# A change to a kernel

A Trainium2 kernel in raw Bass. Each change is traced through the code before it is run; then its result is given, and at the end why.

## The inputs

From the reference program:

~~~python
kernel_name = 'mk_xattn_ffn_d1_seqx_r4_b34ea5'
~~~

The reference program's inputs, by name, type and shape:

~~~text
x: float32 [8, 256, 256]
ctx_1024: float32 [8, 77, 256]
L0_xattn_ln_gamma: float32 [256]
L0_xattn_ln_beta: float32 [256]
L0_xattn_w_q: float32 [256, 1024]
L0_xattn_w_kv: float32 [256, 2048]
L0_xattn_w_out: float32 [1024, 256]
L0_xattn_b_out: float32 [256]
L0_xattn_gate: float32 [1]
L0_ffn_w_gate: int32 [768, 256]
L0_ffn_w_up: int32 [768, 256]
L0_ffn_w_down: int32 [256, 768]
~~~

## The kernel

This version passes the check below. Parts that the changes do not touch are left out, as marked.

~~~python
from contextlib import ExitStack
import concourse.bass as bass
from concourse import mybir
F32 = mybir.dt.float32
F32R = mybir.dt.float32r
I32 = mybir.dt.int32
ACT = mybir.ActivationFunctionType
ALU = mybir.AluOpType
AXIS_X = mybir.AxisListType.X
P = 128
BANK = 512
HEADS = 16
EPS = 1e-5
RSQRT_SEED = 0x5F3759DF
HOISTED = 2
MISC_BANKS = (6, 7, 2)
SCORE_BANKS = (0, 1)
VALUE_BANKS = (3, 4, 5)
LAST_BANKS = (4, 5, 2, 6, 0, 1)
LAST_X1T_BANKS = (0, 3)
LAST_DOWN_BANKS = (3, 7)
# ... lines 22 to 28 stand in the diff
ACT_FIRST = "Ta C0 C1 E2 O0 X XH E3 C2 WO C3 Tb E0 O1 E1 Y1".split()
POOL_FIRST = "P2 Ta X P3 WO B Tb P0 P1 XS2".split()
ACT_FILLS = "Y1".split()
PE_FIRST = "T0 S2 T1 X1T S3 V0 XT G0 G1 T2 G2 G3 S0 T3 G4 G5 V1 S1 D0 O0 O1 D1".split()
DVE_FIRST = "M2 LN Z2 X1 M3 O0 H0 Z3 H1 H2 H3 M0 H4 O1 Z0 H5 M1 Y0 R0 Z1 R1 AG".split()
PE_END = "O0.7 O1.7 G5.7 p0 p1 xa xb wu g0 q0 q1 g1 g2 g3 g4 g5 d0 d1 m0 m1 e0 e1".split()
PE_IN_PIECES = "D0.7 D1.7".split()
ACT_END = ("E3.7 t0.7 t1.7 t2.7 h0.7 C2.7 t3.7 h1.7 C3.7 h2.7 t4.7 h3.7 O1.7 h4.7 xa t5.7 xb h5.7 "
           "t0.8 t1.8 h0.8 t2.8 h1.8 t3.8 h2.8 t4.8 h3.8 t5.8 h4.8 h5.8").split()
DVE_END = ("Z3.7 H0.7 H1.7 H2.7 H3.7 H4.7 O1.7 R0.7 na0 na1 na2 na3 na4 na5 na6 na7 na8 R1.7 nb0 na9 nb1 na10 nb2 na11 nb3 "
           "nb4 nb5 nb6 nb7 nb8 nb9 nb10 nb11 lb xa H5.7 xb H0.8 Y0.7 H1.8 Y1.7 H2.8 H3.8 H4.8 H5.8 Y0.8 Y1.8").split()
POOL_END = "P3.7 h0.7 h1.7 B.7 h2.7 h3.7 h4.7 la h5.7 h0.8 h1.8 h2.8 h3.8 h4.8 h5.8".split()
PE_START = "v0 XT v1 v2 v3 S0 v4 FL S1 v5 v6 v7 v8 v9".split()
ACT_START = "Ta X XH v0 v1 v2 v3 Tb v4 E0 v5 TG E1 v6 v7 v8 v9".split()
DVE_START = "LN B0 B1 B2 BC M0 BR s4 M1 Z0 Z1 s5 s6 s7 BI".split()
POOL_START = "XS F0 F1 F2 VZ Ta X Tb RZ P0 P1".split()
ACT_TS = "0 1 3 5 7 8 10 12 14".split()
T_BANKS_FIRST = (0, 2, 6)
T_BANKS = (4, 2, 6, 0)
STATS_AFTER = "k2 w0 w1 k3 k4 w2 t2 t3".split()
V_BANKS = (4, 5, None, 3, 7, 4, 5, 4, 3, None)
# ... lines 50 to 53 left out
KEYS_WHOLE = 64
QUANT = 1.0 / 127.0
def xattn_ffn_kernel(nc, x, ctx_in, ln_gamma, ln_beta, w_q, w_kv, w_out, b_out, gate,
                     w_gate, w_up, w_down, out):
    B, S, D = x.shape
    K = ctx_in.shape[1]
    INNER = w_q.shape[1]
    DH = INNER // HEADS
    HID = w_gate.shape[0]
    DC = D // P
    NT = S // P
    IC = INNER // P
    FC = HID // P
    HK = HEADS * K
    HG = HEADS // 2
    HB = HG // 2
    CR = B * K
    RC = (CR + P - 1) // P
    HALF = B // 2
    HC = HALF * K
    SCALE = DH ** -0.5
    NU = 2 * NT
    GK = HG * K
    BK = HB * K
    Q = NT * P
    WP = 4
    WK_AT = (0, 1, 2, 4, 6, IC)
    VS = 4
    LN_STEPS = 2 + 9
    X_STEPS = 4 + 12
    HALVES = 2
# ... lines 85 to 95 stand in the diff
    ctx_rows = ctx_in.rearrange("b k d -> (b k) d")
    v_scratch = nc.dram_tensor("v_scratch", (CR, INNER), F32, kind="Internal").ap()
    whole, weights_in, parts_in, before_loop = ExitStack(), ExitStack(), ExitStack(), ExitStack()
    with whole:
        def sem(name):
            return whole.enter_context(nc.semaphore(name))
        def sb(name, shape, dt=F32, where=whole):
            return where.enter_context(nc.sbuf_tensor(name, shape, dt))
        wo_hi = sb("wo_hi", [P, IC, D], F32R)
        wo_lo = sb("wo_lo", [P, IC, D], F32R)
        wv_hi = wo_hi[:].rearrange("p i d -> p (i d)").rearrange("p (c n) -> p c n", c=DC)
        wv_lo = wo_lo[:].rearrange("p i d -> p (i d)").rearrange("p (c n) -> p c n", c=DC)
        ident = sb("ident", [P, P])
# ... lines 109 to 111 left out
        bias = sb("bias", [P, D])
# ... lines 113 to 119 left out
        x_ln = sb("x_ln", [P, NT, D])
        x_hat = sb("x_hat", [P, NT, D])
        with weights_in:
            wv_raw = sb("wv_raw", [P, DC, INNER], where=weights_in)
            with ExitStack() as until_t:
                wqt_hi = sb("wqt_hi", [P, IC, D], F32R, where=until_t)
            wo_raw = sb("wo_raw", [P, IC, D], where=weights_in)
            stats1 = sb("stats1", [P, 2, 6], where=weights_in)
            mv1 = sb("mv1", [P, B * NT, 2], where=weights_in)
            var1 = sb("var1", [P, B * NT], where=weights_in)
            half1 = sb("half1", [P, B * NT], where=weights_in)
            tmp1 = sb("tmp1", [P, B * NT], where=weights_in)
        wg = sb("wg", [P, DC, HID], F32R)
        wu = sb("wu", [P, DC, HID], F32R)
        wd = sb("wd", [P, FC, D], F32R)
        with parts_in:
            ctx_raw = sb("ctx_raw", [P, RC, D], where=parts_in)
            wk_raw = sb("wk_raw", [P, DC, INNER], where=parts_in)
            wk_hi = sb("wk_hi", [P, DC, INNER], F32R, where=parts_in)
            wk_lo = sb("wk_lo", [P, DC, INNER], F32R, where=parts_in)
            wq_raw = sb("wq_raw", [P, DC, INNER], where=parts_in)
        t_all = sb("t_all", [P, DC, B, HK])
        with before_loop:
            wqt_lo = sb("wqt_lo", [P, IC, D], F32R, where=before_loop)
            kt_hi = sb("kt_hi", [P, IC, CR], F32R, where=before_loop)
            kt_lo = sb("kt_lo", [P, IC, CR], F32R, where=before_loop)
            sb("gap", [P, 160 + 2 * IC * D], where=before_loop)
            wg_raw = sb("wg_raw", [P, FC, D], where=before_loop)
            wu_raw = sb("wu_raw", [P, FC, D], where=before_loop)
            wd_raw = sb("wd_raw", [P, DC, HID], where=before_loop)
            ct_hi = sb("ct_hi", [P, DC, CR], F32R, where=before_loop)
            ct_lo = sb("ct_lo", [P, DC, CR], F32R, where=before_loop)
        t_hi = sb("t_hi", [P, DC, HK], F32R)
        t_lo = sb("t_lo", [P, DC, HK], F32R)
        xn = sb("xn", [P, DC, Q])
        xn_hi = sb("xn_hi", [P, DC, Q], F32R)
        xn_lo = sb("xn_lo", [P, DC, Q], F32R)
        probs = sb("probs", [P, NU, GK])
        top = sb("top", [P, NU, HG])
        total = sb("total", [P, NU, HG])
        v_whole = sb("v_whole", [P, 2, HR * DH])
        v_rest = sb("v_rest", [P, 2, HR * DH])
        with ExitStack() as after_t:
            v_out = sb("v_out", [P, VS, INNER], where=after_t)
            x_rooms = sb("x_rooms", [P, 4 * NT, D], where=after_t)
        pt = sb("pt", [P, HR + 1, Q])
        rest = sb("rest", [P, ROOMS, P])
        sb("pt_gap", [P, (HG - HR - 1) * Q - ROOMS * P])
        o_hi = sb("o_hi", [P, IC, Q], F32R)
        o_lo = sb("o_lo", [P, IC, Q], F32R)
        with ExitStack() as raw_read:
            wu_t = sb("wu_t", [P, DC, HID], where=raw_read)
            wd_t = sb("wd_t", [P, FC, D], where=raw_read)
        h_hi = sb("h_hi", [P, FC, Q], F32R)
        h_lo = sb("h_lo", [P, FC, Q], F32R)
        x1_hat = sb("x1_hat", [P, NT, D])
        x2_hi = sb("x2_hi", [P, DC, Q], F32R)
        x2_lo = sb("x2_lo", [P, DC, Q], F32R)
        with ExitStack() as v_made:
            sb("slot", [P, NT, D], where=v_made)
            wg_t = sb("wg_t", [P, DC, HID], where=v_made)
        stream = sb("stream", [P, 2, NT, D])
        tanh_g = sb("tanh_g", [P, 2, Q])
        hid = sb("hid", [P, 2, Q])
        stats = sb("stats", [P, NT, 6])
        mv = sb("mv", [P, NT, 2])
        var_eps = sb("var_eps", [P, NT])
        rstd = sb("rstd", [P, NT])
        tmp = sb("tmp", [P, NT])
        spare = sb("spare", [P, 1])
        ps = whole.enter_context(nc.psum_tensor("ps", [P, 8, BANK], F32))
        ps_p = ps[:, 4:6, :]
        s_in = {n: sem(f"in_{n}") for n in "wq wv wo wg wu wd small".split()}
        s_ctx = [sem("in_ctx_first"), sem("in_ctx_rest")]
        s_wk = [sem(f"in_wk_{i}") for i in range(WP)]
        s_xs = [sem(f"x_for_stats_{i}") for i in range(4)]
        s_vrow = [sem(f"v_rows_{r}_stored") for r in range(RC)]
        s_ident0, s_ident = sem("ident_zeroed"), sem("ident_ready")
        s_job = sem("job_done")
# ... lines 199 to 210 left out
        xln_in, xres_in, v_in, y_out = sem("xln_in"), sem("xres_in"), sem("v_in"), sem("y_out")
        scores_done, pv_done = sem("scores_done"), sem("pv_done")
        pt_done, pt_rest_done = sem("pt_done"), sem("pt_rest_done")
# ... lines 214 to 227 left out
        probs_done, rest_done = sem("probs_whole_done"), sem("probs_rest_done")
        tlo_done, hlo_done = sem("tlo_done"), sem("hlo_done")
        xres_biased, xnlo_done = sem("xres_biased"), sem("xnlo_done")
        shared = [n for n in PE_ORDER if n in ("X1T", "XT", "V0", "V1", "G0", "G1", "G2", "G3", "G4", "G5", "D0", "D1", "O0", "O1")]
        bank = {n: MISC_BANKS[i % len(MISC_BANKS)] for i, n in enumerate(shared)}
        def last_user(b, name):
            at = shared.index(name) - len(MISC_BANKS)
# ... lines 235 to 257 left out
        def wait(eng, s, value):
            if isinstance(value, int) and value <= 0:
                return
            eng.wait_ge(s, value)
# ... lines 262 to 268 left out
        last_v = len(jobs) - 1
# ... lines 270 to 274 left out
        def banks_of(n):
# ... lines 276 to 278 left out
            if j[0] == "k":
                at = 2 * ((j[1] + 1) % 3) if j[1] > 0 else 6
# ... lines 281 to 283 left out
            if j[0] == "t":
                m = n - first_t
                at = T_BANKS_FIRST[m] if m < len(T_BANKS_FIRST) else T_BANKS[m % len(T_BANKS)]
                return [at, at + 1]
            if j[0] == "v":
                at = V_BANKS[n - first_v]
                return [other if at is None else at]
# ... lines 291 to 294 left out
        act_t = {first_t + i for i in range(4 * IC) if str(i % 16) in ACT_TS}
# ... lines 296 to 303 left out
        holder, before = {}, []
# ... lines 305 to 316 left out
        def score_bank(b, u, r):
            return SCORE_BANKS[(2 * NU * b + 2 * u + r) % len(SCORE_BANKS)]
        def last(b):
            return isinstance(b, int) and b == B
        def hid_of(b, f):
            return t_all[:, 0, f, 0:Q] if last(b) else hid[:, f % 2, :]
        def tanh_of(b, f):
            return t_all[:, 1, f, 0:Q] if last(b) else tanh_g[:, f % 2, :]
        def gate_up_psum(b, f):
            if last(b):
                return ps[:, LAST_BANKS[f], :]
            return ps[:, FORMER_GATE_BANK if b == B - 1 and f == FC - 1 else bank[f"G{f}"], :]
        def value_bank(g, j):
            return bank[f"V{g}"] if j == 0 else VALUE_BANKS[j - 1]
        def value_psum(g, i):
            at = bank[f"V{g}"] if i == 0 else VALUE_BANKS[0]
            return ps[:, at:at + (1 if i == 0 else HR - 1), 0:Q]
        def value_chunks(g, i):
            return slice(HR * g, HR * g + 1) if i == 0 else slice(HR * g + 1, HR * (g + 1))
        def tile(t):
            return slice(t * P, (t + 1) * P)
        def down_psum(b, t):
            if last(b):
                return ps[:, LAST_DOWN_BANKS[t], 0:D]
            return ps[:, FORMER_DOWN_BANK if b == B - 1 and t == 0 else bank[f"D{t}"], 0:D]
        def x1t_psum(t):
            return ps[:, LAST_X1T_BANKS[t], 0:DC * P].rearrange("p (c q) -> p c q", c=DC)
        def rows(r):
            return min(P, CR - r * P)
        def psum_of(n):
            j, b = jobs[n], banks_of(n)[0]
            if j[0] == "ctx":
                return ps[:, b, 0:DC * P].rearrange("p (c r) -> p c r", c=DC)[:, :, 0:rows(j[1])]
            if j[0] == "v":
                return ps[0:rows(j[1]), b, :]
            if j[0] == "k":
                return ps[:, b:b + 2, 0:HC]
            if j[0] == "t":
                return ps[:, b:b + 2, 0:HC].rearrange("p e (b k) -> p e b k", k=K)
            return ps[:, b, :].rearrange("p (c r) -> p c r", c=2)
        def v_slot(r):
            return r if r < VS else VS - 2
        def target(n):
# ... lines 360 to 368 left out
            return t_all[:, j[3], j[2] * HALF:(j[2] + 1) * HALF,
                         2 * j[1] * K:2 * (j[1] + 1) * K].rearrange("p b (e k) -> p e b k", e=2)
        def parts(n):
            j = jobs[n]
            if j[0] == "ctx":
                cols = slice(j[1] * P, j[1] * P + rows(j[1]))
                return [(psum_of(n), ct_hi[:, :, cols], ct_lo[:, :, cols])]
# ... lines 376 to 378 left out
            pairs = slice(2 * j[1], 2 * j[1] + 2)
            return [(psum_of(n), wqt_hi[:, pairs, :], wqt_lo[:, pairs, :])]
# ... lines 381 to 428 left out
        block = whole.enter_context(nc.Block())
        @block.sync
        def _(sp):
            def weights_in_place(i):
                if i == 1:
                    sp.wait_ge(s_wol, 1)
                if i == 2:
                    sp.wait_ge(s_ln, 2 * X_STEPS)
                for f in range(FC // 2):
                    evacuated(sp, first_f + i * FC // 2 + f)
                sp.dma_start((wg, wu, wd)[i][:].bitcast(F32), (wg_t, wu_t, wd_t)[i][:]).then_inc(s_wf[i], 16)
            def load_res(b):
                if isinstance(b, int) and b == 0:
                    sp.wait_ge(s_job, last_v + 1)
                if isinstance(b, int) and b == 1:
                    sp.wait_ge(s_wf[0], 16)
                if not (isinstance(b, int) and b < 2):
                    sp.wait_ge(y_out, 16 * (b - 1))
                sp.dma_start(residual_of(b), x_dram[:, b]).then_inc(xres_in, 16)
            def load_ln(n):
                if n < B:
                    sp.wait_ge(xhat_done, NT * n)
                    sp.dma_start(x_ln[:], x_dram[:, n]).then_inc(xln_in, 16)
            def store(b):
                if last(b):
                    for t in range(NT):
                        sp.wait_ge(y_done, NT * (b - 1) + t + 1)
                        sp.dma_start(out_dram[:, b - 1, t], residual_of(b, 1)[:, t]).then_inc(y_out, 16)
                    return
                sp.wait_ge(y_done, NT * b)
                sp.dma_start(out_dram[:, b - 1], residual_of(b, 1)).then_inc(y_out, 16)
            def load_v_whole(n):
                if isinstance(n, int) and n == 1:
                    weights_in_place(0)
                    weights_in_place(1)
                    for s in s_vrow:
                        sp.wait_ge(s, 16)
                if isinstance(n, int) and n == 0:
# ... lines 467 to 488 stand in the diff
            for i in range(WP):
                cols = slice(i * INNER // WP, (i + 1) * INNER // WP)
                sp.dma_start(wk_raw[:, :, cols], w_kv_rows[:, :, cols]).then_inc(s_wk[i], 16)
                if i == 0:
                    sp.dma_start(ctx_raw[:, CTX_FIRST:RC - 1, :], whole_rows[:, CTX_FIRST:RC - 1, :]).then_inc(s_ctx[1], 16)
                    sp.dma_start(ctx_raw[0:rows(RC - 1), RC - 1, :], ctx_rows[(RC - 1) * P:CR, :]).then_inc(s_ctx[1], 16)
            sp.dma_start(wq_raw[:], w_q.rearrange("(c p) n -> p c n", p=P)).then_inc(s_in["wq"], 16)
            def load_room(b):
                sp.dma_start(x_room(b), x_dram[:, b]).then_inc(s_xs[(b - 1) % 4], 16)
            sp.dma_start(x_ln[:], x_dram[:, 0]).then_inc(xln_in, 16)
            for b in range(1, FIRST_X):
                load_room(b)
            sp.dma_start(wv_raw[:], w_kv_rows[:, :, INNER:2 * INNER]).then_inc(s_in["wv"], 16)
            for name, raw, w in (("wg", wg_raw, w_gate), ("wu", wu_raw, w_up), ("wd", wd_raw, w_down)):
                sp.dma_start(raw[:].bitcast(I32), w.rearrange("(r p) n -> p r n", p=P)).then_inc(s_in[name], 16)
            load_room(4)
            sp.dma_start(gamma[:], ln_gamma.rearrange("(c p) -> p c", p=P),
                          allow_slow_non_contiguous=True).then_inc(s_in["small"], 16)
            sp.dma_start(beta[:], ln_beta.rearrange("(c p) -> p c", p=P),
                          allow_slow_non_contiguous=True).then_inc(s_in["small"], 16)
            sp.dma_start(tgate[:], gate.rearrange("(a n) -> a n", a=1).to_broadcast([P, 1])).then_inc(s_in["small"], 16)
            sp.dma_start(bias[:], b_out.rearrange("(a n) -> a n", a=1).to_broadcast([P, D])).then_inc(s_in["small"], 16)
            for b in range(5, B):
# ... lines 512 to 541 stand in the diff
            other_rounds(SP_ORDER, stages)
            body(SP_ORDER, stages, B, now=False, nxt=False)
            sp.wait_ge(y_out, 16 * (B - 1 + NT))
        @block.tensor
        def _(pe):
            mm = nc.tensor.matmul
            def first_keys(o, ws):
                pe.wait_ge(s_wkh, 1)
                for n2 in range(2):
                    cols = slice(n2 * HC, (n2 + 1) * HC)
                    rows_read = (HC - 1) // P if n2 == 0 else RC - 1
                    pe.wait_ge(s_act, by_act[rows_read])
                    for c in range(DC):
                        mm(o[:, n2, :], wk_hi[:, c, ws], ct_hi[:, c, cols], start=c == 0, stop=False)
                    if n2 == 0:
                        pe.wait_ge(s_wkl, 1)
                    for c in range(DC):
                        mm(o[:, n2, :], wk_lo[:, c, ws], ct_hi[:, c, cols], start=False, stop=False)
            def last_of_first_keys(o, ws):
                for n2 in range(2):
                    cols = slice(n2 * HC, (n2 + 1) * HC)
                    pe.wait_ge(s_dve, by_dve[(HC - 1) // P if n2 == 0 else RC - 1])
                    for c in range(DC):
                        ins = mm(o[:, n2, :], wk_hi[:, c, ws], ct_lo[:, c, cols], start=False, stop=c == DC - 1)
                return ins
            def job(n):
# ... lines 568 to 575 left out
                if kind == "ctx":
# ... lines 577 to 579 left out
                    for c in range(DC):
                        ins = nc.tensor.transpose(o[:, c, :], ctx_raw[0:m, j[1], c * P:(c + 1) * P], ident[0:m, 0:m])
                if kind == "k":
                    i = j[1]
                    ws = slice(i * P, (i + 1) * P)
# ... lines 585 to 588 left out
                    for n2 in range(2) if i > 0 else ():
                        cols = slice(n2 * HC, (n2 + 1) * HC)
# ... lines 591 to 596 left out
                if kind == "wq":
                    if j[1] == 0:
                        pe.wait_ge(s_in["wq"], 16)
# ... lines 600 to 604 left out
                if kind == "t":
                    i, half, c = j[1:]
# ... lines 607 to 609 left out
                    cols = slice(half * HC, (half + 1) * HC)
# ... lines 611 to 617 left out
                if kind == "v":
                    if n == first_v:
                        pe.wait_ge(s_wvl, 1)
                    cols = slice(j[2] * BANK, (j[2] + 1) * BANK)
# ... lines 622 to 626 left out
                if kind in ("wg", "wu", "wd"):
                    if j[1] == 0:
                        which = ("wg", "wu", "wd").index(kind)
                        pe.wait_ge(s_float[which], 1)
                        if which > 0:
                            pe.wait_ge(s_large[which - 1], 1)
# ... lines 633 to 642 left out
                ins.then_inc(s_job, 1)
# ... lines 644 to 649 left out
            def transpose_largest():
                pe.wait_ge(s_row, 1)
                pe.wait_ge(xn_done, DC)
                nc.tensor.transpose(ps[0:1, bank["XT"], 0:P], largest_row[:], ident[:]).then_inc(s_rows, 1)
# ... lines 654 to 664 left out
            def scores(b, u):
                g, t = divmod(u, NT)
# ... lines 667 to 670 left out
                qs = slice(t * P, (t + 1) * P)
                for r in range(2):
                    o = ps[:, score_bank(b, u, r), 0:BK]
                    wait(pe, sub_done, 2 * NU * b + 2 * u + r + 1 - len(SCORE_BANKS))
                    cols = slice((g * HG + r * HB) * K, (g * HG + (r + 1) * HB) * K)
                    for c in range(DC):
                        mm(o, xn_hi[:, c, qs], t_hi[:, c, cols], start=c == 0, stop=False)
                    if t == 0 and r == 0:
                        pe.wait_ge(tlo_done, 2 * b + g + 1)
                    for c in range(DC):
                        mm(o, xn_hi[:, c, qs], t_lo[:, c, cols], start=False, stop=False)
                    if u == 0 and r == 0:
                        pe.wait_ge(xnlo_done, b + 1)
                    for c in range(DC):
                        ins = mm(o, xn_lo[:, c, qs], t_hi[:, c, cols], start=False, stop=c == DC - 1)
                    ins.then_inc(scores_done, 1)
            def transpose_probs(b, g, t):
                u = NT * g + t
                pe.wait_ge(probs_done, NU * b + u + 1)
                if isinstance(b, int) and b == 0 and u == 0:
                    for at in (4, 5):
                        evacuated(pe, last_v - V_BANKS[::-1].index(at))
                if t == 0:
                    wait(pe, olo_done, NU * b + 2 * g)
# ... lines 695 to 701 stand in the diff
            def values(b, g):
                pe.wait_ge(pt_copied, NU * b + NT * (g + 1))
                pe.wait_ge(pt_rest_copied, 2 * b + g + 1)
                if g == 0:
                    pe.wait_ge(v_in, 16 * V_LOADS * (b + 1))
# ... lines 707 to 725 stand in the diff
                if isinstance(n, int) and n == 0:
                    evacuated(pe, last_t)
                    evacuated(pe, last_t - 1)
                if isinstance(n, int) and n == 1:
                    pe.wait_ge(s_flag, 1)
                claim(n - 1, "XT")
                for c in range(DC):
                    for t in range(NT):
                        ins = nc.tensor.transpose(ps[:, bank["XT"], c * Q + t * P:c * Q + (t + 1) * P],
                                                  x_hat[:, t, c * P:(c + 1) * P], ident[:])
                ins.then_inc(xt_done, 1)
            def transpose_x1(b):
                pe.wait_ge(x1hat_done, NT * b)
                for c in range(DC):
                    for t in range(NT):
                        ins = nc.tensor.transpose(ps[:, bank["X1T"], c * Q + t * P:c * Q + (t + 1) * P],
                                                  x1_hat[:, t, c * P:(c + 1) * P], ident[:])
                ins.then_inc(x2t_done, 1)
            def transpose_x1_tile(t):
# ... lines 745 to 749 left out
                for c in range(DC):
                    ins = nc.tensor.transpose(x1t_psum(t)[:, c, :], x1_hat[:, t, c * P:(c + 1) * P], ident[:])
                ins.then_inc(x2t_done, 1)
            def whole(ap, general):
                return ap.bitcast(F32) if general else ap
            def gate_up(b, f, general):
# ... lines 756 to 760 left out
                fs = slice(f * P, (f + 1) * P)
                o = gate_up_psum(b, f)
                for w, at in ((wg, 0), (wu, Q)):
                    for x2 in (x2_hi, x2_lo):
                        if f == 0 and at == 0 and x2 is x2_lo:
                            pe.wait_ge(x2lo_done, b)
                        for c in range(DC):
                            ins = mm(o[:, at:at + Q], whole(w[:, c, fs], general), whole(x2[:, c, :], general),
# ... lines 769 to 819 left out
            def project(b, t):
# ... lines 821 to 825 left out
                for i in range(IC):
                    if t == 0 and i % HR < 2:
                        pe.wait_ge(ohi_done, NU * b + 2 * (i // HR) + i % HR + 1)
                    mm(o, o_hi[:, i, ts], wo_hi[:, i, :], start=i == 0, stop=False)
                    mm(o, o_hi[:, i, ts], wo_lo[:, i, :], start=False, stop=False)
                    if t == 0 and i % HR < 2:
                        pe.wait_ge(olo_done, NU * b + 2 * (i // HR) + i % HR + 1)
# ... lines 833 to 870 left out
        def _(act):
            def copy(n):
                act.wait_ge(s_job, n + 1)
# ... lines 874 to 881 left out
            def wk_part(i):
                cols = slice(WK_AT[i] * P, WK_AT[i + 1] * P)
                act.wait_ge(s_wk[WK_AT[i] * WP // IC], 16)
                nc.scalar.copy(wk_hi[:, :, cols], wk_raw[:, :, cols]).then_inc(s_wkh, 1)
            def wout_hi():
                act.wait_ge(s_in["wo"], 16 * 4)
                act.wait_ge(s_job, last_v + 1)
                nc.scalar.copy(wo_hi[:], wo_raw[:]).then_inc(s_woh, 1)
# ... lines 890 to 898 left out
            def tanh_of_gate():
                act.wait_ge(s_in["small"], 64)
                nc.scalar.activation(tgate[:], tgate[:], ACT.Tanh).then_inc(s_tgate, 1)
            def exponentials(b, u):
                act.wait_ge(sub_done, 2 * (NU * b + u + 1))
                nc.scalar.activation(probs[:, u, :], probs[:, u, :], ACT.Exp, scale=SCALE).then_inc(exp_done, 1)
            def copy_pt(b, g, t):
                u = NT * g + t
                act.wait_ge(pt_done, NU * b + u + 1)
                if t == 0:
                    wait(act, pv_done, 2 * b + g)
# ... lines 910 to 913 left out
                nc.scalar.copy(pt[:, 0:HR, t * P:(t + 1) * P],
                               ps_p[:, 0, :].rearrange("k (j q) -> k j q", j=HR)).then_inc(pt_copied, 1)
                if t == NT - 1:
                    act.wait_ge(pt_rest_done, NU * b + u + 1)
                    nc.scalar.copy(pt[:, HR, :], ps_p[:, 1, 0:Q]).then_inc(pt_rest_copied, 1)
            def copy_o(b, g):
                act.wait_ge(pv_done, 2 * b + g + 1)
                for i in range(2):
                    n = 2 * g + i
                    if n == 0:
                        wait(act, proj_done, NT * b)
# ... lines 925 to 929 left out
            def split_t(n, g):
                if isinstance(n, int) and n == 0:
                    act.wait_ge(s_job, last_t + 1)
                    act.wait_ge(s_dve, max(by_dve[m] for m in by_dve if m <= last_t))
                    act.wait_ge(s_act, max(by_act[m] for m in by_act if m <= last_t))
                if not (isinstance(n, int) and n == 0):
                    act.wait_ge(scores_done, 2 * (NU * (n - 1) + NT * (g + 1)))
# ... lines 937 to 939 left out
            def affine_x(n):
                act.wait_ge(xt_done, n + 1)
                if isinstance(n, int) and n == 0:
                    act.wait_ge(s_in["small"], 64)
# ... lines 944 to 946 left out
                for c in range(DC):
                    nc.scalar.activation(xn[:, c, :], ps[:, bank["XT"], c * Q:(c + 1) * Q], ACT.Identity,
                                         scale=gamma[:, c:c + 1], bias=beta[:, c:c + 1]).then_inc(xn_done, 1)
            def split_x(n):
                act.wait_ge(xn_done, DC * (n + 1))
                if not (isinstance(n, int) and n == 0):
                    act.wait_ge(scores_done, 2 * NU * n)
                nc.scalar.copy(xn_hi[:], xn[:]).then_inc(xnhi_done, 1)
            def split_x2(b):
                act.wait_ge(x2t_done, b)
                nc.scalar.copy(x2_hi[:], ps[:, bank["X1T"], :].rearrange("p (c q) -> p c q", c=DC)).then_inc(x2hi_done, 1)
# ... lines 958 to 960 left out
            def tanh(b, f):
# ... lines 962 to 964 left out
                nc.scalar.activation(tanh_of(b, f), gate_up_psum(b, f)[:, 0:Q], ACT.Tanh,
                                     scale=QUANT / 2).then_inc(tanh_done, 1)
# ... lines 967 to 992 left out
        def _(pool):
            nc.gpsimd.memset(ident[:], 0.0).then_inc(s_ident0, 1)
            pool.wait_ge(s_ident0, 1)
            nc.gpsimd.affine_select(out=ident[:], in_=ident[:], compare_op=ALU.not_equal, fill=1.0,
# ... lines 997 to 999 left out
            for i in range(len(WK_AT) - 1):
                cols = slice(WK_AT[i] * P, WK_AT[i + 1] * P)
                pool.wait_ge(s_wkh, i + 1)
                nc.gpsimd.tensor_tensor(wk_lo[:, :, cols], wk_raw[:, :, cols], wk_hi[:, :, cols].bitcast(F32),
                                        ALU.subtract).then_inc(s_wkl, 1)
            pool.wait_ge(s_in["wv"], 16)
# ... lines 1006 to 1014 left out
            def x_scales(first, end):
                pool.wait_ge(consts_set, 3)
                pool.wait_ge(s_aggr, NT * end)
                at = slice(NT * first, NT * end)
                step(nc.gpsimd.tensor_copy(mean1[:, at], mv1[:, at, 0]))
                step(nc.gpsimd.tensor_scalar(var1[:, at], mv1[:, at, 1], 1.0 + EPS, EPS * EPS, ALU.mult, ALU.add))
                rsqrt(step, rstd1[:, at], var1[:, at], half1[:, at], tmp1[:, at])
                assert steps[0] % X_STEPS == 0
            def to_float(i):
                name, raw = (("wg", wg_raw), ("wu", wu_raw), ("wd", wd_raw))[i]
                pool.wait_ge(s_in[name], 16)
                nc.gpsimd.tensor_copy(raw[:], raw[:].bitcast(I32)).then_inc(s_float[i], 1)
            def wout_lo():
                pool.wait_ge(s_woh, 1)
                nc.gpsimd.tensor_tensor(wo_lo[:], wo_raw[:], wo_hi[:].bitcast(F32), ALU.subtract).then_inc(s_wol, 1)
            def zero_rest():
                pool.wait_ge(s_job, last_t + 1)
                nc.gpsimd.memset(v_rest[:], 0.0).then_inc(v_zeroed, 1)
            def zero_ends():
                for row in range(RC):
                    if v_slot(row) < 2:
                        pool.wait_ge(s_vrow[row], 16)
                nc.gpsimd.memset(rest[:], 0.0).then_inc(rest_zeroed, 1)
# ... lines 1038 to 1056 stand in the diff
                nc.gpsimd.tensor_tensor(t_lo[:, :, cols], t_all[:, :, n, cols], t_hi[:, :, cols].bitcast(F32),
                                        ALU.subtract).then_inc(tlo_done, 1)
            def split_xn(n):
                pool.wait_ge(xnhi_done, n + 1)
                nc.gpsimd.tensor_tensor(xn_lo[:], xn[:], xn_hi[:].bitcast(F32), ALU.subtract).then_inc(xnlo_done, 1)
            def split_h(b, f):
                if b == 1 and f == 0:
                    pool.wait_ge(s_wf[2], 16)
                pool.wait_ge(hhi_done, FC * (b - 1) + f + 1)
                nc.gpsimd.tensor_tensor(h_lo[:, f, :], hid_of(b, f), h_hi[:, f, :].bitcast(F32),
                                        ALU.subtract).then_inc(hlo_done, 1)
            def normalise_x1_first_tile():
                pool.wait_ge(x2t_done, B - 1)
                pool.wait_ge(ln_step, LN_STEPS * B)
                nc.gpsimd.tensor_scalar(x1_hat[:, 0, :], residual_of(B, 1)[:, 0, :], mv[:, 0, 0:1], rstd[:, 0:1],
                                        ALU.subtract, ALU.mult).then_inc(last_x1hat, 1)
            def bias_x(b):
# ... lines 1074 to 1076 left out
                nc.gpsimd.tensor_tensor(residual_of(b), residual_of(b), bias[:].unsqueeze(1).to_broadcast([P, NT, D]),
# ... lines 1078 to 1080 left out
            for u in range(NU):
# ... lines 1082 to 1085 left out
            stages["XS"], stages["XS2"] = ("start", x_scales, 0, FIRST_X), ("first", x_scales, FIRST_X, B)
            stages["WO"] = ("first", wout_lo)
# ... lines 1088 to 1095 left out
        def _(dve):
            nc.vector.memset(tanh_g[:, 0, 0:P], 0.0).then_inc(s_warm, 1)
            def copy(n):
                dve.wait_ge(s_job, n + 1)
# ... lines 1100 to 1120 left out
            def gated_bias():
                dve.wait_ge(s_tgate, 1)
                nc.vector.tensor_scalar(bias[:], bias[:], tgate[:, 0:1], None, ALU.mult).then_inc(s_bias, 1)
# ... lines 1124 to 1132 left out
            def exactness():
                dve.wait_ge(s_rows, 1)
                nc.vector.reduce_max(largest_of_all[:], ps[0:1, bank["XT"], 0:P], AXIS_X).then_inc(s_flag, 1)
# ... lines 1136 to 1143 left out
            def maxima(b, u):
                half = 2 * (NU * b + u)
                psum = [ps[:, score_bank(b, u, r), 0:BK].rearrange("p (h k) -> p h k", k=K) for r in range(2)]
                heads = [slice(r * HB, (r + 1) * HB) for r in range(2)]
                for r in range(2):
                    dve.wait_ge(scores_done, half + r + 1)
                    if b > 0:
                        dve.wait_ge(sub_done, half + r + 1 - 2 * NU)
                    nc.vector.reduce_max(top[:, u, heads[r]], psum[r], AXIS_X).then_inc(max_done, 1)
                if b > 0:
                    dve.wait_ge(rest_done, NU * (b - 1) + u + 1)
                for r in range(2):
                    dve.wait_ge(max_done, half + r + 1)
# ... lines 1157 to 1160 left out
            def sums(b, u):
                dve.wait_ge(exp_done, NU * b + u + 1)
                if not (isinstance(b, int) and b == 0):
                    dve.wait_ge(probs_done, NU * (b - 1) + u + 1)
                nc.vector.reduce_sum(total[:, u, :], probs[:, u, :].rearrange("p (h k) -> p h k", k=K),
                                     AXIS_X).then_inc(sum_done, 1)
                dve.wait_ge(sum_done, NU * b + u + 1)
                nc.vector.reciprocal(total[:, u, :], total[:, u, :]).then_inc(rec_done, 1)
            def split_o(b, g):
                for i in range(2):
                    n = 2 * g + i
                    dve.wait_ge(ohi_done, NU * b + n + 1)
                    if n == 0:
                        wait(dve, proj_done, NT * b)
# ... lines 1175 to 1180 left out
            def hidden(b, f):
# ... lines 1182 to 1185 left out
                nc.vector.scalar_tensor_tensor(hid_of(b, f), tanh_of(b, f), 1.0,
                                               gate_up_psum(b, f)[:, 0:Q], ALU.add, ALU.mult).then_inc(gated, 1)
                dve.wait_ge(gated, n + 1)
                nc.vector.tensor_tensor(hid_of(b, f), hid_of(b, f), gate_up_psum(b, f)[:, Q:2 * Q],
                                        ALU.mult).then_inc(hid_done, 1)
            def normalise_x(n):
# ... lines 1192 to 1196 left out
                for t in range(NT):
                    col = NT * n + t
                    at = slice(col, col + 1) if isinstance(n, int) else bass.ds(col, 1)
                    nc.vector.tensor_scalar(x_hat[:, t, :], x_ln[:, t, :], mean1[:, at], rstd1[:, at],
                                            ALU.subtract, ALU.mult).then_inc(xhat_done, 1)
            def result(b, t):
                dve.wait_ge(down_done, NT * (b - 1) + t + 1)
                x1 = residual_of(b, 1)[:, t, :]
                nc.vector.scalar_tensor_tensor(x1, down_psum(b, t), 0.5 * QUANT ** 3, x1, ALU.mult, ALU.add).then_inc(y_done, 1)
            def residual(b, t):
# ... lines 1207 to 1210 left out
                nc.vector.scalar_tensor_tensor(x1, ps[:, bank[f"O{t}"], 0:D], tgate[:, 0:1], x1,
                                               ALU.mult, ALU.add).then_inc(x1_done, 1)
# ... lines 1213 to 1238 left out
            def normalise_x1(b):
                dve.wait_ge(ln_step, LN_STEPS * (b + 1))
                if b == 0:
                    dve.wait_ge(s_job, len(jobs))
                for t in range(NT):
                    nc.vector.tensor_scalar(x1_hat[:, t, :], residual_of(b)[:, t, :], mv[:, t, 0:1], rstd[:, t:t + 1],
                                            ALU.subtract, ALU.mult).then_inc(x1hat_done, 1)
            def scale_step_tile(t, i):
# ... lines 1247 to 1257 left out
                if i == 2:
                    nc.vector.tensor_scalar(rstd[:, col].bitcast(I32), var_eps[:, col].bitcast(I32), -0.5, RSQRT_SEED,
                                            ALU.mult, ALU.add).then_inc(counted, 1)
                elif i % 3 == 0:
                    nc.vector.tensor_tensor(tmp[:, col], rstd[:, col], rstd[:, col], ALU.mult).then_inc(counted, 1)
                elif i % 3 == 1:
                    nc.vector.scalar_tensor_tensor(tmp[:, col], tmp[:, col], -0.5, var_eps[:, col], ALU.mult,
                                                   ALU.mult).then_inc(counted, 1)
                else:
                    nc.vector.scalar_tensor_tensor(rstd[:, col], tmp[:, col], 1.5, rstd[:, col], ALU.add,
                                                   ALU.mult).then_inc(counted, 1)
            def normalise_last_tile():
                dve.wait_ge(last_ln_step, LN_STEPS)
                nc.vector.tensor_scalar(x1_hat[:, 1, :], residual_of(B, 1)[:, 1, :], mv[:, 1, 0:1], rstd[:, 1:2],
                                        ALU.subtract, ALU.mult).then_inc(x1hat_done, 1)
# ... lines 1273 to 1322 left out
~~~

## The check

Each version is built for the chip and then run in the instruction-level simulator with its race detector on. The run must end, and the outputs must be finite and agree with the reference within bounds. A version can fail by a data race, a semaphore race, a deadlock, NaN or inf, wrong values, a read of memory that it has not written, or a refusal by the build. The simulator fills memory that was never written with NaN and refuses most reads of bytes that still belong to an earlier tile.

## Change 1, to the kernel above

~~~diff
--- before.py
+++ after.py
@@ -22,7 +22,7 @@
 FORMER_GATE_BANK = 6
 FORMER_DOWN_BANK = 1
 PE_ORDER = "T0 S2 T1 X1T S3 V0 XT G0 G1 G2 T2 G3 S0 T3 G4 G5 V1 S1 O0 O1 D0 D1".split()
-DVE_ORDER = "LN1 M2 Z2 LN X1 M3 O0 H0 Z3 H1 H2 M0 H3 H4 O1 Z0 H5 M1 R0 Z1 R1 AG Y0 Y1".split()
+DVE_ORDER = "LN1 M2 LN Z2 X1 M3 O0 H0 Z3 H1 H2 H3 M0 H4 O1 Z0 H5 M1 R0 Z1 R1 AG Y0 Y1".split()
 ACT_ORDER = "Ta C0 C1 E2 X1 O0 X t0 XH WO t1 E3 t2 h0 C2 Tb t3 h1 C3 h2 t4 E0 h3 O1 h4 t5 h5 E1".split()
 POOL_ORDER = "P2 Ta X h0 P3 B WO h1 h2 h3 h4 Tb P0 h5 P1 XS2".split()
 SP_ORDER = "RES V LN WD OUT".split()
@@ -85,11 +85,11 @@
     HR = HG // HALVES
     NEW = K - KEYS_WHOLE
     ROOMS = 2
-    NEXT = HALVES * K
     assert KEYS_WHOLE + NEW == K
-    V_LOADS = HALVES + HG
-    REST = P // HR
-    assert HALVES * KEYS_WHOLE == P and 0 < HALVES * NEW <= REST and 1 + len(VALUE_BANKS) == HR
+    V_LOADS = HG + HG
+    PARTS = 2
+    ROWS = KEYS_WHOLE // PARTS
+    assert HR * ROWS == P and 0 < HALVES * NEW <= ROWS and 1 + len(VALUE_BANKS) == HR and HALVES * DH == P
     assert HB * K <= BANK and DC == 2 and NT == 2 and 2 * DH == P and RC == VS + 1 and K <= P
     x_dram = x.rearrange("b (t p) d -> p b t d", p=P)
     out_dram = out.rearrange("b (t p) d -> p b t d", p=P)
@@ -467,22 +467,19 @@
                     sp.wait_ge(v_zeroed, 1)
                 wait(sp, pv_done, 2 * n)
                 v_rows = v_scratch.rearrange("(b k) n -> b k n", k=K)[n]
-                whole_keys = (slice(NEW, K), slice(0, KEYS_WHOLE))
-                for r in range(HALVES):
-                    half = slice(r * KEYS_WHOLE, (r + 1) * KEYS_WHOLE)
-                    sp.dma_start(v_whole[half].rearrange("k g (j d) -> k (g j) d", d=DH),
-                                 v_rows[whole_keys[r]].rearrange("k (h r d) -> k r h d", r=HALVES, d=DH)[:, r]).then_inc(v_in, 16)
-            def load_v_rest(n, r, heads=range(HR)):
+                by_bank = v_rows[0:KEYS_WHOLE].rearrange("(a k) (g c m) -> a c k g m", a=PARTS, g=2, c=HR)
+                for a in range(PARTS):
+                    for c in range(HR):
+                        sp.dma_start(v_whole[c * ROWS:(c + 1) * ROWS, :, a * P:(a + 1) * P], by_bank[a, c]).then_inc(v_in, 16)
+            def load_v_rest(n, *heads):
                 v_rows = v_scratch.rearrange("(b k) n -> b k n", k=K)[n]
-                by_head = v_rows.rearrange("k (g j r d) -> k r j g d", g=2, r=HALVES, d=DH)
-                rest_keys = (slice(0, NEW), slice(KEYS_WHOLE, K))
-                for j in heads:
-                    first, e = j * REST + r * NEW, (r + j) % 2
-                    sp.dma_start(v_rest[first:first + NEW, :, e * DH:(e + 1) * DH], by_head[rest_keys[r], r, j]).then_inc(v_in, 16)
+                by_head = v_rows[KEYS_WHOLE:K].rearrange("k (g h d) -> h k g d", g=2, d=DH)
+                for h in heads:
+                    first, e = h * ROWS // HALVES, h % HALVES
+                    sp.dma_start(v_rest[first:first + NEW, :, e * DH:(e + 1) * DH], by_head[h]).then_inc(v_in, 16)
             def load_v(n):
                 load_v_whole(n)
-                for r in range(HALVES):
-                    load_v_rest(n, r)
+                load_v_rest(n, *range(HG))
             w_kv_rows = w_kv.rearrange("(c p) n -> p c n", p=P)
             whole_rows = ctx_rows[0:(RC - 1) * P, :].rearrange("(r p) d -> p r d", p=P)
             sp.dma_start(ctx_raw[:, 0:CTX_FIRST, :], whole_rows[:, 0:CTX_FIRST, :]).then_inc(s_ctx[0], 16)
@@ -512,30 +509,28 @@
                 sp.wait_ge(s_stat, NT * (b - 3))
                 load_room(b)
             sp.wait_ge(s_job, last_t + 1)
-            out_rows = w_out.rearrange("(i j r d) m -> j r d i m", j=2, r=HALVES, d=DH)
-            wo_pairs = wo_raw.rearrange("p (i j) m -> p j i m", j=2)
+            out_rows = w_out.rearrange("(i p) m -> p i m", p=P)
             def load_wo(*which):
-                for j in which:
-                    for e in range(2):
-                        sp.dma_start(wo_pairs[e * DH:(e + 1) * DH, j], out_rows[j, (e + j) % 2]).then_inc(s_in["wo"], 16)
+                for i in which:
+                    cols = slice(i * HALVES, (i + 1) * HALVES)
+                    sp.dma_start(wo_raw[:, cols, :], out_rows[:, cols, :]).then_inc(s_in["wo"], 16)
             load_ln(1)
-            load_wo(0)
+            load_wo(0, 1, 2)
             for r in range(RC):
                 for n in range(2):
                     evacuated(sp, first_v + 2 * r + n)
                 sp.dma_start(v_scratch[r * P:r * P + rows(r), :],
                              v_out[0:rows(r), v_slot(r), :]).then_inc(s_vrow[r], 16)
                 if r == 0:
-                    load_wo(1)
+                    load_wo(3)
                 if r == 1:
                     sp.wait_ge(s_vrow[0], 16)
                     load_v_whole(0)
-                    load_v_rest(0, 0, range(HR - 1))
+                    load_v_rest(0, 0, 1, 2)
                 if r == 2:
-                    load_v_rest(0, 0, range(HR - 1, HR))
-                    load_v_rest(0, 1, range(HR // 2))
+                    load_v_rest(0, 3, 4, 5)
                 if r == 3:
-                    load_v_rest(0, 1, range(HR // 2, HR))
+                    load_v_rest(0, 6, 7)
             stages = {"RES": ("now", load_res), "LN": ("next", lambda n: load_ln(n + 1)), "WD": ("first", weights_in_place, 2),
                       "OUT": ("ffn", store), "V": ("next", load_v)}
             first_round(SP_ORDER, stages)
@@ -695,7 +690,9 @@
                 else:
                     pe.wait_ge(pt_copied, NU * b + u)
                 for j in range(HR):
-                    ins = nc.tensor.transpose(ps_p[:, 0, j * P:(j + 1) * P], probs[:, u, j * NEXT + NEW:j * NEXT + NEW + P], ident[:])
+                    e, part = divmod(j, PARTS)
+                    keys = probs[:, u, :].rearrange("p (c e k) -> p e c k", e=HALVES, k=K)[:, e, :, part * ROWS:(part + 1) * ROWS]
+                    ins = nc.tensor.transpose(ps_p[:, 0, j * P:(j + 1) * P], keys, ident[:])
                 ins.then_inc(pt_done, 1)
                 pe.wait_ge(rest_done, NU * b + u + 1)
                 nc.tensor.transpose(ps_p[:, 1, t * P:(t + 1) * P], rest[:, (NU * b + u) % ROOMS, :], ident[:]).then_inc(pt_rest_done, 1)
@@ -707,19 +704,18 @@
                 if isinstance(b, int) and b == 0 and g == 0:
                     evacuated(pe, last_v)
                 claim(b, f"V{g}")
-                for turn in range(2):
-                    for r in range(HALVES):
-                        for j in range(HR):
-                            if (j // 2 + j + r) % 2 == turn:
-                                e = (r + j) % 2
-                                half = slice(r * KEYS_WHOLE, (r + 1) * KEYS_WHOLE)
-                                mm(ps[e * DH:(e + 1) * DH, value_bank(g, j), 0:Q],
-                                   v_whole[half, g, j * DH:(j + 1) * DH], pt[half, j, :], start=True, stop=False)
-                for e in range(2):
-                    for j in range(HR):
-                        part = slice(j * REST, j * REST + HALVES * NEW)
-                        ins = mm(ps[e * DH:(e + 1) * DH, value_bank(g, j), 0:Q],
-                                 v_rest[part, g, e * DH:(e + 1) * DH], pt[part, HR, :], start=False, stop=True)
+                def quarter(c):
+                    return slice(c * ROWS, (c + 1) * ROWS)
+                for a in range(PARTS):
+                    for c in range(HR):
+                        for e in range(HALVES):
+                            mm(ps[e * DH:(e + 1) * DH, value_bank(g, c), 0:Q],
+                               v_whole[quarter(c), g, (HALVES * a + e) * DH:(HALVES * a + e + 1) * DH],
+                               pt[quarter(c), PARTS * e + a, :], start=a == 0, stop=False)
+                for c in range(HR):
+                    for e in range(HALVES):
+                        ins = mm(ps[e * DH:(e + 1) * DH, value_bank(g, c), 0:Q],
+                                 v_rest[quarter(c), g, e * DH:(e + 1) * DH], pt[quarter(c), HR, :], start=False, stop=True)
                 ins.then_inc(pv_done, 1)
             def transpose_x(n):
                 pe.wait_ge(xhat_done, NT * (n + 1))
@@ -1038,19 +1034,16 @@
             def normalise(b, u):
                 pool.wait_ge(rec_done, NU * b + u + 1)
                 n = NU * b + u
-                pairs = probs[:, u, :].rearrange("p (j c) -> p j c", c=NEXT)
-                whole = pairs[:, :, NEW:NEW + P].rearrange("p j (r k) -> p j r k", r=HALVES)
-                scale = total[:, u, :].rearrange("p (j r) -> p j r", r=HALVES).unsqueeze(3)
-                nc.gpsimd.tensor_tensor(whole, whole, scale.to_broadcast([P, HR, HALVES, KEYS_WHOLE]),
-                                        ALU.mult).then_inc(probs_done, 1)
+                heads = probs[:, u, :].rearrange("p (h k) -> p h k", k=K)
+                whole = heads[:, :, 0:KEYS_WHOLE]
+                scale = total[:, u, :].unsqueeze(2)
+                nc.gpsimd.tensor_tensor(whole, whole, scale.to_broadcast([P, HG, KEYS_WHOLE]), ALU.mult).then_inc(probs_done, 1)
                 if n == 0:
                     pool.wait_ge(rest_zeroed, 1)
                 wait(pool, pt_rest_done, n + 1 - ROOMS)
-                at = probs[:, u, :]
-                ends = bass.AP(at.tensor, at.offset, [at.ap[0], [NEXT, HR], [NEXT - NEW, HALVES], [1, NEW]])
-                to = rest[:, n % ROOMS, :].rearrange("p (j k) -> p j k", j=HR)[:, :, 0:HALVES * NEW]
-                nc.gpsimd.tensor_tensor(to.rearrange("p j (r k) -> p j r k", r=HALVES), ends,
-                                        scale.to_broadcast([P, HR, HALVES, NEW]), ALU.mult).then_inc(rest_done, 1)
+                to = rest[:, n % ROOMS, :].rearrange("p (h k) -> p h k", h=HG)[:, :, 0:NEW]
+                nc.gpsimd.tensor_tensor(to, heads[:, :, KEYS_WHOLE:K], scale.to_broadcast([P, HG, NEW]),
+                                        ALU.mult).then_inc(rest_done, 1)
             def split_t(n, g):
                 pool.wait_ge(thi_done, 2 * n + g + 1)
                 cols = slice(g * GK, (g + 1) * GK)
~~~

### Trace

1. Hunks in order.
- Constants: `DVE_ORDER` moves LN before Z2 and H3 before M0. `NEXT` and `REST` go; `PARTS`, `ROWS` arrive; `V_LOADS` changes.
- SP: `load_v_whole` and `load_v_rest` re-lay `v_whole` and `v_rest`, counted on `v_in`. `load_wo` re-lays `wo_raw` on `s_in["wo"]`, and the startup calls are redistributed.
- PE: `transpose_probs` takes a strided slice of `probs`; `values` uses 32-row tiles into `value_bank`.
- Pool: `normalise` re-lays the whole part in `probs` and the remainder in `rest`.

2. Sizes. `2 * DH == P` gives DH = 64. HEADS 16 gives INNER 1024, IC 8, HG 8, HB 4, HR 4. D = 256 and Q = 256. ROWS = 64 // 2 = 32, and 4 * 32 = 128 satisfies the assert. HALVES * NEW <= 32 gives NEW <= 16, the same bound as the old REST of 32. K = 77 with B = 8 gives 616 rows and RC = 5, which fits, so NEW = 13 is used below. HALVES * DH = 128 also holds. The two deleted names have no remaining use on a printed line.

3. `load_v_whole`. `by_bank` splits keys as (a k) = 2 x 32 and columns as (g c m) = 2 x 4 x 128. `by_bank[a, c]` is [32, 2, 128]; the target `v_whole[c*32:(c+1)*32, :, a*128:(a+1)*128]` is also [32, 2, 128], inside [P, 2, 256]. For a = 0, 1 and c = 0..3 the eight rectangles tile the buffer exactly. Row 32c + k, column 128a + 64e + d holds key 32a + k of head 8g + 2c + e. Dim 0 alone steps partitions.

4. `load_v_rest`. Head h goes to rows 16h..16h+12 and columns (h % 2) * 64; source `by_head[h]` is [13, 2, 64] and the target matches. h = 0 starts at 0, h = 3 at 48, h = 7 at 112, ending at 124. The zeros beside these blocks come from `memset(v_rest[:], 0.0)`, and the first load follows `sp.wait_ge(v_zeroed, 1)`. Later batches rewrite the same rectangles, so the zeros survive.

5. Does `v_in` count right? Eight plus eight DMAs equal V_LOADS = 16. Startup issues 8 + heads 0,1,2 at r = 1, heads 3,4,5 at r = 2 and 6,7 at r = 3: 16 in all. PE waits 256 * (b+1). Could early completions of batch n+1 fill the count? `wait(sp, pv_done, 2 * n)` holds that batch until the values of all earlier batches completed, which themselves needed the full count. The same wait covers overwriting of both buffers.

6. Memory under the first V loads. Buffer shapes are unchanged, so addresses are too. `v_whole` and `v_rest` lie over the old kt region, read by the t jobs; `zero_rest` waits `s_job, last_t + 1` before signalling `v_zeroed`. The source of batch 0 is rows 0..76, in scratch tile 0, and `sp.wait_ge(s_vrow[0], 16)` precedes the reads. n = 1 waits for every `s_vrow`.

7. `load_wo`. i = 0..3 writes chunk pairs 0-1, 2-3, 4-5, 6-7, [128, 2, 256] each. Four DMAs give 64, which is `16 * 4` in `wout_hi`. Three are now issued before the loop over `r`, where two were before; `wo_raw` reuses `wqt_hi`, an equal size, but `sp.wait_ge(s_job, last_t + 1)` stands before them all. Row p of chunk i is w_out row 128i + p, that is head 2i + e.

8. `normalise`. `heads[:, :, 0:64]` is [P, 8, 64]; `total[:, u, :].unsqueeze(2)` broadcasts to that. The remainder reads columns 64:K, which the first multiply leaves alone, so no double scaling. `rest` becomes 8 blocks of 16 with 13 written; `rest_zeroed` precedes the first write, and `pt_rest_done, n + 1 - ROOMS` guards room reuse. All operands are SBUF, legal for this engine.

9. `transpose_probs`. j = 0 gives e 0, part 0; j = 1 gives e 0, part 1; j = 3 gives e 1, part 1. `keys` is [P, 4, 32], element c*32 + k being head 2c + e, key 32 part + k. The furthest, c = 3, e = 1, key 63, is inside GK. The output is 128 columns of bank 4. Is a two-step free pattern legal for this operand? The total is 128 elements, dim 0 steps one row, and the Trainium skill's SBUF page lets every later dim be an element step along the partition. How the builder's transpose compares a 3-D input with a 2-D output is not printed; this remains a residual doubt, not a demonstrated fault.

10. `values`. The stationary operand is `v_whole[quarter(c), g, (2a+e)*64...]`, [32, 64]; the moving one is `pt[quarter(c), 2e+a, :]`, [32, 256]. Both name head 2c + e, keys 32a..32a+31. Example: c = 3, a = 1, e = 0 reads rows 96..127, columns 128..191 and chunk 1, matching j = 1 of step 9. The remainder uses `pt[quarter(c), 4, :]`: rows 16e..16e+12 of the quarter meet V, the other head's rows meet zeros, and padding is zero times zero. All 32 rows were written.

11. Can PSUM be harmed? Row tile c writes only `value_bank(g, c)`, so different row tiles write different banks; the Trainium skill's PSUM page makes a shared bank between row tiles the hazard. e = 0 and e = 1 occupy quadrants 0-1 and 2-3, so `start=a == 0` in one clears nothing of the other. Each bank sees a = 0 start, a = 1, then stop. Matmuls complete in program order, so `pv_done` on the last covers all. Starts 0, 32, 64, 96 and output starts 0, 64 are legal tile positions.

12. Output layout. Bank c, half e is chunk HR*g + c by `value_chunks`, head 2(4g + c) + e, agreeing with step 7.

13. Can H3 before M0 deadlock? H3 needs G3, t3 and `hid[:, 1]` free of h1. PE has `T2 G3 S0`, so G3 precedes S0 and does not need M0. S0's score banks need M3, ahead of H0. G3's bank is G0's, released by H0. ACT has `C2 Tb t3 h1`, all before E0; C2 needs T2, which needs P2 and Z2, early. Pool reaches h1 after P3, which needs Z3, also early. The cycle does not form. H3's exact waits are left out.

14. LN before Z2: LN normalises the next batch from `x_ln`, loaded by SP in the preceding round after that round's V wait, and x_hat is freed by the earlier XT. None of this needs the current Z2. Z2 touches `total`, LN touches `x_hat`; their counters are separate. `DVE_FIRST` already lists both new orders.

15. Forecast: layouts, counts and zero padding agree end to end, and no fault follows from a printed line. The riskiest new access is the 32-row matmul set in `values`, closed by one bank per row tile and by `wait_ge(v_in, 16 * V_LOADS * (b + 1))`. The 3-D transpose operand and the hidden waits of the reordered DVE stages carry the remaining risk. It should pass.

Verdict before the run: it passes the check (chance of passing: 83 in 100).

### Result

The version was refused by the build.

~~~text
AssertionError: matmul: the stationary operand (lhsT) lowers to [[2464, 128], [154, 4], [1, 32]], which must be a [K, M] pattern with exactly one free dimension (got 3 dims including the partition dim); slice or rearrange lhsT so its free dims merge (the compiler back end: "RHS AP can only have one free dimension")
  line 859, in _: first_round(PE_FIRST, stages_of(False))
  line 424, in first_round: body(order, stages, 0, ffn=False)
  line 416, in body: fn(b, *args)
  line 695, in transpose_probs: ins = nc.tensor.transpose(ps_p[:, 0, j * P:(j + 1) * P], keys, ident[:])
~~~

## Trying a fix

The build refuses the `keys` operand of the transpose in `transpose_probs`. In its pattern, [2464, 128] is the partition dim: 2464 = NU * GK = 4 * 616. [154, 4] steps over c by HALVES * K = 2 * 77, and [1, 32] is ROWS. The gaps between same-parity heads keep the free dims from merging, while lhsT must have exactly one. The change's `keys` line caused this by replacing a contiguous slice of P columns; step 9 doubted the 3-D shape, but not for this rule. A repair must give each transpose one free run and land it on rows 32c, where `values` reads `quarter(c)`. Four 32-column transposes do so in place; compacting `probs` on Pool within its own buffer would overlap its own source. The remainder transpose and the operands in `values` have one free dimension each.

~~~diff
--- before.py
+++ after.py
@@ -692,6 +692,8 @@
                 for j in range(HR):
                     e, part = divmod(j, PARTS)
-                    keys = probs[:, u, :].rearrange("p (c e k) -> p e c k", e=HALVES, k=K)[:, e, :, part * ROWS:(part + 1) * ROWS]
-                    ins = nc.tensor.transpose(ps_p[:, 0, j * P:(j + 1) * P], keys, ident[:])
+                    for c in range(HR):
+                        first = (HALVES * c + e) * K + part * ROWS
+                        ins = nc.tensor.transpose(ps_p[c * ROWS:(c + 1) * ROWS, 0, j * P:(j + 1) * P],
+                                                  probs[:, u, first:first + ROWS], ident[:])
                 ins.then_inc(pt_done, 1)
                 pe.wait_ge(rest_done, NU * b + u + 1)
~~~

Each stationary operand is now [128, 32] with one unit-step run, and outputs start at partitions 0, 32, 64 and 96. The four blocks fill the same 128 rows in the order `values` expects. All share one row span, so no two row tiles meet in the bank; the last transpose still signals `pt_done` once. Remaining risks are the builder's treatment of narrow transposes at partition offsets and faults the refusal hid, notably the left-out waits around H3. Chance of passing: 77 in 100.

The patched version was refused by the build.

~~~text
DOES NOT COMPILE: (Matmult: I-860)Source Kernel "kernel:"File "kernel.py",line 696 [INTERNAL_ERROR] [NCC_IBIR151] PSUM partition on transpose matrix multiplication outputs must be 0, got partition 32 instead!
[cut]
~~~

### A second try, on top of the first

The first fault is gone: the one-run operand drew no complaint. The patch fell short at the output: line 696, its new transpose, is refused because a transpose's PSUM output must start at partition 0, and the block for c = 1 starts at ROWS = 32. The message is cut after its stack begins. Rows 32, 64 and 96 still have to be reached, since `values` takes `quarter(c)` there. A plain `mm` with the `probs` columns stationary and `ident` moving gives the same product, probs.T times the identity, and `values` already issues `mm` at partition e * DH = 64. Each block is a complete sum, so it needs start=True and stop=True. The other printed transposes write from partition 0.

~~~diff
--- before.py
+++ after.py
@@ -694,6 +694,6 @@
                     for c in range(HR):
                         first = (HALVES * c + e) * K + part * ROWS
-                        ins = nc.tensor.transpose(ps_p[c * ROWS:(c + 1) * ROWS, 0, j * P:(j + 1) * P],
-                                                  probs[:, u, first:first + ROWS], ident[:])
+                        ins = mm(ps_p[c * ROWS:(c + 1) * ROWS, 0, j * P:(j + 1) * P],
+                                 probs[:, u, first:first + ROWS], ident[:], start=True, stop=True)
                 ins.then_inc(pt_done, 1)
                 pe.wait_ge(rest_done, NU * b + u + 1)
~~~

An ordinary matmul is not bound by the refused transpose rule, and 32 columns at partitions 0, 32, 64 and 96 are column tiles. Multiplying finite F32 values by the identity keeps them; each start clears bits in one quadrant only, where no sum is open. The 16 matmuls finish in order before `pt_done`. New risk lies in the 32-row output at 96 and in faults that both refusals hid, such as the reordered H3 or an operand in `values`. Chance of passing: 77 in 100.

The patched version passed the check.

The run confirms that the build accepts the plain matmuls and the check passes; the patched version was not run on a chip. The fault is cured: each operand is one run and the rows reach their quarters. Given up is one transpose per chunk, now four matmuls, sixteen per `transpose_probs` call. "The other printed transposes write from partition 0" rests for `job` on left-out lines that set `o`, so it is only likely there.

## Why change 1 failed

The deciding rule comes from the build's message: a stationary operand has exactly one free dimension. The kernel that passed sliced `probs[:, u, j * NEXT + NEW:j * NEXT + NEW + P]`: the last 64 keys of one head and the first 64 of the next are adjacent, one run of 128.

The first try met a second rule, also from a message: a transpose's PSUM output starts at partition 0. The old call wrote all 128 rows, from partition 0. Neither refusal shows what a chip would do, because no program was built.

The trace in hindsight. Step 9 stopped at the right line but decided it wrongly. It asked whether "a two-step free pattern" is "legal for this operand", and answered from the SBUF rule that every later dim is an element step along the partition. That rule says where dims may point, not how many free dims a stationary operand may have. The remaining doubt was then aimed at comparing "a 3-D input with a 2-D output", a different matter from the one refused. Step 15 listed the operand only under "the remaining risk", wrongly ranked the matmuls in `values` as the riskiest access, and forecast a pass.

The printed code showed the difference: the removed line and the other printed `nc.tensor.transpose` calls pass their data without a rearrange. Treating the data as lhsT would have raised the one-free-dim question; the limit itself stands in the message. The layout arithmetic in steps 3, 4, 10 and 12 agrees with the code, and the patched version keeps that layout.

To carry over. When a change replaces a contiguous slice given to a TensorE transpose or as lhsT with a rearranged one, write out its [step, count] pairs and check that the free dims merge into one; the builder refuses a stationary operand with more than one. If the slice is split instead, check that each transpose still writes PSUM from partition 0, or use a plain matmul by the identity, which the build accepted at partitions 32, 64 and 96.
